# A change to a kernel

A Trainium2 kernel in Tile for eight cores. Each change is traced through the code before it is run; then its result is given, and at the end why.

## The inputs

From the reference program:

~~~python
kernel_name = 'mk_adj_resnorm_d4_adj_r2_22e05a'
~~~

The reference program's inputs, by name, type and shape, before any split over the cores:

~~~text
x: bfloat16 [4096, 128]
adj: bfloat16 [4096, 4096]
L0_gnn_W_self: bfloat16 [128, 128]
L0_gnn_W_neigh: bfloat16 [128, 128]
L1_gnn_kernel: bfloat16 [128, 128]
L1_gnn_bias: bfloat16 [128]
L2_gnn_W1: bfloat16 [128, 128]
L2_gnn_b1: bfloat16 [128]
L2_gnn_W2: bfloat16 [128, 128]
L2_gnn_b2: bfloat16 [128]
L3_gnn_W: bfloat16 [128, 128]
L3_gnn_b: bfloat16 [128]
~~~

## The kernel

This version passes the check below.

~~~python
from concourse import mybir
import concourse.bass as bass
from concourse.masks import make_identity
F32 = mybir.dt.float32
BF = mybir.dt.bfloat16
ALU = mybir.AluOpType
ACTF = mybir.ActivationFunctionType
ET = mybir.EngineType
GROUPS = [list(range(8))]
def input_shard_spec():
    return {"adj": (("core_a", "core_b", "hbm"), None)}
def kernel(tc, ins, outs):
    nc = tc.nc
    out = outs[0]
    x, adj = ins["x"], ins["adj"]
    with tc.sbuf_pool(name="sb", bufs=1) as pool, tc.psum_pool(name="ps", bufs=1) as pp:
        A = [pool.tile([128, 4096], BF, name=f"A{t}") for t in range(4)]
        X = pool.tile([128, 8, 2, 256], BF, name="X")
        own = pool.tile([128, 2, 256], BF, name="own")
        def load_a(t, h):
            u, v = t // 2, t % 2
            src = adj[u * 256:(u + 1) * 256, h * 2048:(h + 1) * 2048].rearrange("(p v) j -> p v j", v=2)
            nc.sync.dma_start(out=A[t][:, h * 2048:(h + 1) * 2048], in_=src[:, v, :])
        load_a(0, 0)
        nc.sync.dma_start(out=X[:], in_=x.rearrange("(r u p v) d -> p r u (v d)", r=8, u=2, p=128))
        load_a(0, 1)
        for t in range(1, 4):
            load_a(t, 0)
            load_a(t, 1)
        names = ["L0_gnn_W_self", "L0_gnn_W_neigh", "L1_gnn_kernel", "L2_gnn_W1", "L2_gnn_W2", "L3_gnn_W"]
        W = {}
        for i, n in enumerate(names):
            W[n] = pool.tile([128, 128], BF, name=n)
            (nc.scalar if i < 2 else nc.gpsimd).dma_start(out=W[n][:], in_=ins[n][:, :])
        pid = nc.gpsimd.partition_id()
        nc.gpsimd.dma_start(out=own[:], in_=x[bass.ds(pid * 512, 512), :].rearrange("(u p v) d -> p u (v d)", u=2, p=128))
        B = {}
        for n in ["L1_gnn_bias", "L2_gnn_b1", "L2_gnn_b2", "L3_gnn_b"]:
            B[n] = pool.tile([1, 128], BF, name=n)
            nc.gpsimd.dma_start(out=B[n][:], in_=ins[n].rearrange("(o d) -> o d", o=1))
        idf = pool.tile([128, 128], F32, name="idf")
        make_identity(nc, idf[:])
        idb = pool.tile([128, 128], BF, name="idb")
        nc.vector.tensor_copy(idb[:], idf[:])
        ones = pool.tile([1, 128], BF, name="ones")
        nc.vector.memset(ones[:], 1.0)
        eps = pool.tile([128, 1], F32, name="eps")
        nc.vector.memset(eps[:], 1e-5)
        warm = pool.tile([128, 512], BF, name="warm")
        nc.vector.memset(warm[:], 0.0)
        AT = pool.tile([128, 16, 512], F32, name="AT")
        ATb = AT[:].bitcast(BF).rearrange("p g (i two) -> p g two i", two=2)
        H = [[pool.tile([128, 8, 128], BF, name=f"H{q}_{t}") for t in range(4)] for q in range(6)]
        junk = pool.tile([128, 2048], BF, name="junk")
        degp = pool.tile([128, 4, 2], F32, name="degp")
        deg = pool.tile([128, 4], F32, name="deg")
        rdeg = pool.tile([128, 4], F32, name="rdeg")
        z2 = pool.tile([128, 4, 128], F32, name="z2")
        tp = [pp.tile([128, 512], F32, name=f"tp{i}") for i in range(3)]
        yps = [pp.tile([128, 512], F32, name=f"y{i}") for i in range(4)]
        misc = pp.tile([128, 512], F32, name="misc")
        def hpiece(q, t):
            if q == 0:
                u, v = t // 2, t % 2
                return lambda r: X[:, r, u, v * 128:(v + 1) * 128]
            return lambda r: H[q - 1][t][:, r, :]
        def mm(q, t, r, b, start, stop):
            u, v = t // 2, t % 2
            nc.tensor.matmul(yps[b][:, 0:128], hpiece(q, t)(r), ATb[:, r * 2 + u, v, b * 128:(b + 1) * 128], start=start, stop=stop)
        def zp(q, t):
            return misc[:, t * 128:(t + 1) * 128] if q == 0 else (tp + [misc])[t][:, 0:128]
        resid = [None] * 4
        with tc.collective(replica_groups=GROUPS, shared_outs=[t[:] for row in H for t in row], sems=24) as cc:
            def send(q, t, src):
                inc = cc.remote_dma_broadcast_einops(H[q][t][:], src[:], remote_sem=cc.sems[q * 4 + t], repeat="R p f -> S p R f")
                cc.wait_inc(cc.sems[q * 4 + t], inc, acquire=[H[q][t][:]])
            WN = ["L0_gnn_W_neigh", "L1_gnn_kernel", "L2_gnn_W1", "L2_gnn_W2", "L3_gnn_W", "L3_gnn_W"]
            BN = [None, "L1_gnn_bias", "L2_gnn_b1", "L2_gnn_b2", "L3_gnn_b", "L3_gnn_b"]
            def copy_y(q, t):
                yt = pool.tile([128, 128], BF, name=f"yt{q}_{t}")
                nc.scalar.copy(yt[:], yps[t][:, 0:128])
                return yt
            def epilogue(q, t, yt):
                z = zp(q, t)
                if BN[q] is not None:
                    nc.tensor.matmul(z, ones[:], B[BN[q]][:], start=True, stop=False)
                nc.tensor.matmul(z, yt[:], W[WN[q]][:], start=BN[q] is None, stop=True)
                o = pool.tile([128, 128], BF, name=f"o{q}_{t}")
                if q == 2:
                    nc.vector.tensor_scalar(out=o[:], in0=z, scalar1=0.0, scalar2=None, op0=ALU.max)
                elif q == 4:
                    nc.scalar.activation(out=o[:], in_=z, func=ACTF.Silu)
                else:
                    s = pool.tile([128, 128], F32, name=f"s{q}_{t}")
                    if q == 0:
                        nc.vector.scalar_tensor_tensor(out=s[:], in0=z, scalar=rdeg[:, t:t + 1], in1=z2[:, t, :], op0=ALU.mult, op1=ALU.add)
                    elif q == 5:
                        g = pool.tile([128, 128], F32, name=f"g{q}_{t}")
                        nc.scalar.activation(out=g[:], in_=z, func=ACTF.Silu)
                        nc.vector.tensor_tensor(out=s[:], in0=g[:], in1=resid[t][:], op=ALU.add)
                    else:
                        nc.vector.scalar_tensor_tensor(out=s[:], in0=z, scalar=0.0, in1=resid[t][:], op0=ALU.max, op1=ALU.add)
                    st = pool.tile([128, 6], F32, name=f"st{q}_{t}")
                    mv = pool.tile([128, 2], F32, name=f"mv{q}_{t}")
                    nc.vector.bn_stats(st[:], s[:])
                    nc.vector.bn_aggr(mv[:], st[:])
                    sd = pool.tile([128, 1], F32, name=f"sd{q}_{t}")
                    nc.scalar.activation(out=sd[:], in_=mv[:, 1:2], func=ACTF.Sqrt, bias=eps[:])
                    nc.vector.reciprocal(out=sd[:], in_=sd[:])
                    nc.vector.tensor_scalar(out=o[:], in0=s[:], scalar1=mv[:, 0:1], scalar2=sd[:], op0=ALU.subtract, op1=ALU.mult)
                    resid[t] = o
                send(q, t, o)
            pending = []
            def tick():
                for e in list(pending):
                    e[0] -= 1
                    if e[0] <= 0:
                        pending.remove(e)
                        e[1]()
            def finish_block(q, t, lag):
                yt = copy_y(q, t)
                pending.append([lag, lambda: epilogue(q, t, yt)])
            with tc.manual_schedule(engines={ET.PE}):
                for k in range(16):
                    nc.tensor.matmul(misc[:], warm[:, 0:128], warm[:], start=True, stop=True)
                n = 0
                def transp(t, g):
                    nonlocal n
                    pt = tp[n % 3]
                    Af = A[t][:].bitcast(F32)
                    for i in range(4):
                        w = g * 4 + i
                        nc.tensor.transpose(pt[:, i * 128:(i + 1) * 128], Af[:, w * 128:(w + 1) * 128], idf[:])
                    dst = AT[:, g * 4:(g + 1) * 4, t * 128:(t + 1) * 128]
                    src = pt[:].rearrange("p (k i) -> p k i", k=4)
                    nc.scalar.copy(dst, src)
                    n += 1
                def degree(t):
                    for h in range(2):
                        nc.vector.tensor_scalar(out=junk[:], in0=A[t][:, h * 2048:(h + 1) * 2048], scalar1=1.0, scalar2=None,
                                                op0=ALU.mult, op1=ALU.add, accum_out=degp[:, t, h:h + 1])
                    nc.vector.tensor_tensor(out=deg[:, t:t + 1], in0=degp[:, t, 0:1], in1=degp[:, t, 1:2], op=ALU.add)
                    nc.vector.tensor_scalar(out=deg[:, t:t + 1], in0=deg[:, t:t + 1], scalar1=1.0, scalar2=None, op0=ALU.max)
                    nc.vector.reciprocal(out=rdeg[:, t:t + 1], in_=deg[:, t:t + 1])
                def mm0(t, g):
                    for i in range(4):
                        ru = g * 4 + i
                        for v in range(2):
                            mm(0, (ru % 2) * 2 + v, ru // 2, t, start=(ru == 0 and v == 0), stop=(ru == 15 and v == 1))
                todo = []
                for t in range(4):
                    degree(t)
                    for g in range(4):
                        transp(t, g)
                        todo.append((t, g))
                        if len(todo) > 2:
                            a = todo.pop(0)
                            mm0(*a)
                            tick()
                            if a[1] == 3:
                                finish_block(0, a[0], 2)
                        if (t, g) == (0, 2):
                            xT = pool.tile([128, 4, 128], BF, name="xT")
                            xTp = misc[:].bitcast(BF)[:, 0:512]
                            for k in range(4):
                                u, v = k // 2, k % 2
                                nc.tensor.transpose(xTp[:, k * 128:(k + 1) * 128], own[:, u, v * 128:(v + 1) * 128], idb[:])
                            nc.vector.tensor_copy(xT[:].rearrange("p k i -> p (k i)"), xTp)
                        if (t, g) == (1, 0):
                            for k in range(4):
                                nc.tensor.matmul(misc[:, k * 128:(k + 1) * 128], xT[:, k, :], W["L0_gnn_W_self"][:], start=True, stop=True)
                            nc.vector.tensor_tensor(out=z2[:].rearrange("p k d -> p (k d)"), in0=misc[:], in1=own[:].rearrange("p u f -> p (u f)"), op=ALU.add)
                for a in todo:
                    mm0(*a)
                    tick()
                    if a[1] == 3:
                        finish_block(0, a[0], 2)
                for q in range(1, 6):
                    order = [(0, -1), (1, 0), (2, 0), (1, 1), (3, 0), (2, 1), (3, 1), (1, 2), (2, 2), (3, 2), (1, 3), (2, 3), (3, 3)]
                    for k, b in order:
                        if b < 0:
                            for r in range(8):
                                for c in range(4):
                                    mm(q, k, r, c, start=(r == 0), stop=False)
                                if r % 2 == 1:
                                    tick()
                        else:
                            for r in range(8):
                                mm(q, k, r, b, start=False, stop=(k == 3 and r == 7))
                            tick()
                        if k == 3:
                            finish_block(q, b, 1)
                while pending:
                    tick()
        for t in range(4):
            u, v = t // 2, t % 2
            dst = out.rearrange("(r u p v) d -> p r u v d", r=8, u=2, p=128)[:, :, u, v, :]
            nc.sync.dma_start(out=dst, in_=H[5][t][:])
~~~

## The check

Each version is built for the chip and then run in the instruction-level simulator with its race detector on. The run must end, and the outputs must be finite and agree with the reference within bounds. A version can fail by a data race, a semaphore race, a deadlock, NaN or inf, wrong values, a read of memory that it has not written, or a refusal by the build. The simulator fills memory that was never written with NaN and refuses most reads of bytes that still belong to an earlier tile. Tile gives a tile its slot at its first write; tiles of one tag take their slots in the order in which the code first writes them, while other ready work may be reordered; a deadlock over slots is found when the kernel is built. The race detector takes semaphore waits and drains, with what follows from them, as order. Queue order serves between TensorE's matmuls and transposes, except in the row-tile case below; on another engine it does not order a compute instruction's write after an earlier compute instruction's read, whatever the distance. It also counts as data races, when nothing orders them, two engines on one PSUM bank and 32-partition quadrant, reads included; two matmuls from different row tiles of one tiling mode into one bank and quadrant; and two Pool instructions in which different Q7 cores both read or both write the same 16 partitions, the cores being counted from each operand's start partition. A wait on an engine's compute instruction covers its earlier compute instructions. Most reads of SBUF or PSUM bytes last written under another tensor's name are refused, padding included.

## Change 1, to the kernel above

~~~diff
--- before.py
+++ after.py
@@ -25,29 +25,28 @@
         nc.sync.dma_start(out=X[:], in_=x.rearrange("(r u p v) d -> p r u (v d)", r=8, u=2, p=128))
         load_a(0, 1)
         for t in range(1, 4):
-            load_a(t, 0)
-            load_a(t, 1)
-        names = ["L0_gnn_W_self", "L0_gnn_W_neigh", "L1_gnn_kernel", "L2_gnn_W1", "L2_gnn_W2", "L3_gnn_W"]
+            u, v = t // 2, t % 2
+            src = adj[u * 256:(u + 1) * 256, :].rearrange("(p v) j -> p v j", v=2)
+            nc.sync.dma_start(out=A[t][:], in_=src[:, v, :])
+        idf = pool.tile([128, 128], F32, name="idf")
+        make_identity(nc, idf[:])
+        warm = pool.tile([128, 512], BF, name="warm")
+        nc.vector.memset(warm[:], 0.0)
+        idb = pool.tile([128, 128], BF, name="idb")
+        nc.vector.tensor_copy(idb[:], idf[:])
+        eps = pool.tile([128, 1], F32, name="eps")
+        nc.vector.memset(eps[:], 1e-5)
+        names = ["L0_gnn_W_neigh", "L0_gnn_W_self", "L1_gnn_kernel", "L2_gnn_W1", "L2_gnn_W2", "L3_gnn_W"]
         W = {}
         for i, n in enumerate(names):
             W[n] = pool.tile([128, 128], BF, name=n)
             (nc.scalar if i < 2 else nc.gpsimd).dma_start(out=W[n][:], in_=ins[n][:, :])
-        pid = nc.gpsimd.partition_id()
-        nc.gpsimd.dma_start(out=own[:], in_=x[bass.ds(pid * 512, 512), :].rearrange("(u p v) d -> p u (v d)", u=2, p=128))
         B = {}
         for n in ["L1_gnn_bias", "L2_gnn_b1", "L2_gnn_b2", "L3_gnn_b"]:
-            B[n] = pool.tile([1, 128], BF, name=n)
-            nc.gpsimd.dma_start(out=B[n][:], in_=ins[n].rearrange("(o d) -> o d", o=1))
-        idf = pool.tile([128, 128], F32, name="idf")
-        make_identity(nc, idf[:])
-        idb = pool.tile([128, 128], BF, name="idb")
-        nc.vector.tensor_copy(idb[:], idf[:])
-        ones = pool.tile([1, 128], BF, name="ones")
-        nc.vector.memset(ones[:], 1.0)
-        eps = pool.tile([128, 1], F32, name="eps")
-        nc.vector.memset(eps[:], 1e-5)
-        warm = pool.tile([128, 512], BF, name="warm")
-        nc.vector.memset(warm[:], 0.0)
+            B[n] = pool.tile([128, 128], BF, name=n)
+            nc.gpsimd.dma_start(out=B[n][:], in_=ins[n].rearrange("(o d) -> o d", o=1).broadcast_to([128, 128]))
+        pid = nc.vector.partition_id()
+        nc.vector.tensor_copy(own[:], X[:, bass.ds(pid, 1), :, :].rearrange("p o u f -> p (o u) f"))
         AT = pool.tile([128, 16, 512], F32, name="AT")
         ATb = AT[:].bitcast(BF).rearrange("p g (i two) -> p g two i", two=2)
         H = [[pool.tile([128, 8, 128], BF, name=f"H{q}_{t}") for t in range(4)] for q in range(6)]
@@ -83,7 +82,7 @@
             def epilogue(q, t, yt):
                 z = zp(q, t)
                 if BN[q] is not None:
-                    nc.tensor.matmul(z, ones[:], B[BN[q]][:], start=True, stop=False)
+                    nc.tensor.matmul(z, idb[:], B[BN[q]][:], start=True, stop=False)
                 nc.tensor.matmul(z, yt[:], W[WN[q]][:], start=BN[q] is None, stop=True)
                 o = pool.tile([128, 128], BF, name=f"o{q}_{t}")
                 if q == 2:
@@ -105,8 +104,11 @@
                     nc.vector.bn_stats(st[:], s[:])
                     nc.vector.bn_aggr(mv[:], st[:])
                     sd = pool.tile([128, 1], F32, name=f"sd{q}_{t}")
-                    nc.scalar.activation(out=sd[:], in_=mv[:, 1:2], func=ACTF.Sqrt, bias=eps[:])
-                    nc.vector.reciprocal(out=sd[:], in_=sd[:])
+                    if q == 5:
+                        nc.gpsimd.tensor_scalar(out=sd[:], in0=mv[:, 1:2], scalar1=1e-5, scalar2=-0.5, op0=ALU.add, op1=ALU.pow)
+                    else:
+                        nc.scalar.activation(out=sd[:], in_=mv[:, 1:2], func=ACTF.Sqrt, bias=eps[:])
+                        nc.vector.reciprocal(out=sd[:], in_=sd[:])
                     nc.vector.tensor_scalar(out=o[:], in0=s[:], scalar1=mv[:, 0:1], scalar2=sd[:], op0=ALU.subtract, op1=ALU.mult)
                     resid[t] = o
                 send(q, t, o)
@@ -179,11 +181,10 @@
                     order = [(0, -1), (1, 0), (2, 0), (1, 1), (3, 0), (2, 1), (3, 1), (1, 2), (2, 2), (3, 2), (1, 3), (2, 3), (3, 3)]
                     for k, b in order:
                         if b < 0:
-                            for r in range(8):
-                                for c in range(4):
+                            for c in range(4):
+                                for r in range(8):
                                     mm(q, k, r, c, start=(r == 0), stop=False)
-                                if r % 2 == 1:
-                                    tick()
+                                tick()
                         else:
                             for r in range(8):
                                 mm(q, k, r, b, start=False, stop=(k == 3 and r == 7))
~~~

### Trace

1. The diff, in order.
 - A[1..3] load by one DMA each, not two; A[0] keeps `load_a`.
 - idf, idb, warm and eps move ahead of the weights; `ones` goes.
 - The first two weight names swap.
 - `own` comes from X by a Vector copy at a register offset, not from DRAM.
 - The four biases become [128,128] tiles filled by a broadcast DMA.
 - The bias matmul takes `idb` as stationary operand.
 - For q == 5, `sd` comes from one GpSimd `tensor_scalar` (add, pow).
 - In layers 1 to 5 the (0,-1) step loops c outside r, with a tick per c.

2. Loads. For t = 1, u = 0 and v = 1: `adj[0:256, :]` viewed "(p v) j -> p v j" is [128,2,4096], and `src[:, 1, :]` is [128,4096], matching `A[t][:]`. For t = 3, u = 1 and v = 1, rows 256 to 511. The two old halves covered columns 0:2048 and 2048:4096 of the same rows, so the bytes agree. Could the new outer names u, v and src leak into a helper? `load_a`, `hpiece` and `mm` each assign their own u and v, and the final output loop reassigns them. No leak.

3. Does anything still use `ones`? Its one reader was the bias matmul, which now reads `idb[:]`. idf is filled by `make_identity` before `nc.vector.tensor_copy(idb[:], idf[:])`, and Tile places that cross-engine wait. The readers of idb are the xT transposes and the epilogues, all later in the code. The moved memsets touch only their own tiles. Both swapped weights still have i < 2, so both stay on the scalar queue, and the dictionary is keyed by name.

4. Does `own` hold the same rows? X is loaded by "(r u p v) d -> p r u (v d)" with r=8, u=2, p=128, so v=2 and X[p,r,u,v*128+d] = x[r*512+u*256+p*2+v, d]. The old DMA took rows pid*512 onward as "(u p v) d -> p u (v d)", giving own[p,u,v*128+d] = x[pid*512+u*256+p*2+v, d]. With r = pid the two are equal. For pid 0 the element offset is 0, for pid 3 it is 1536, for pid 7 it is 3584, and 3584+512 = 4096 is exactly the row length.
 The slice is [128,1,2,256]. The stride of o is 2*256 = 512, so o and u merge. The result [128,2,256] matches `own[:]`. Partitions come from dim 0 and every later step stays inside the row, which is the form the Trainium skill's SBUF page demands. Offsets are multiples of 1024 bytes, aligned for bf16. The register now belongs to Vector, the engine of the copy that uses it. The copy depends on the X DMA, and own's readers (xT transposes, z2 add) follow it. Closed.

5. Bias. `ins[n].rearrange("(o d) -> o d", o=1).broadcast_to([128, 128])` repeats 128 elements over 128 partitions. The DMA page allows a repeating source and forbids only a repeating destination; the destination names each element once. There is no cast, BF to BF.
 The matmul was ones[1,128].T @ B[1,128]; it is now idb.T @ B with K = 128, so z[i,d] = B[i,d] = bias[d]. Both write [128,128] with start=True, stop=False, and the weight matmul follows at once with start False. Does another start in that bank fall between? The two matmuls are adjacent on PE, whose order is fixed by `manual_schedule`, and zp gives tp[t] or misc, a bank apiece for q >= 1. No. Space: a [1,128] bf16 tile already reserved 256 bytes on every partition, so B costs the same and `ones` frees some.

6. GpSimd `sd`. (var + 1e-5)^-0.5 equals the reciprocal of Sqrt(var + eps). Operands: mv[:,1:2] and sd[:], both F32 in SBUF, so the rule that GpSimd cannot touch PSUM is not met; z stays with Scalar. mv is written by `bn_aggr` on Vector and sd is read by Vector, both cross-engine dependencies that Tile tracks. Each sd{q}_{t} and mv{q}_{t} has its own name and bufs=1, so no slot is reused. Is there a Q7 overlap? Both operands start at partition 0, so core k reads and writes partitions 16k to 16k+15, as any other Pool work here starting at 0 does. The variance is nonnegative, so the base of pow is at least 1e-5 and no NaN arises. For q = 0, 1 and 3 the Sqrt path is unchanged. The Trainium skill does not say whether GpSimd takes pow; nothing printed forbids it.
 Could the Pool instruction block a send for ever? epilogue(5,t) needs bn_aggr, then sd, then o, then the send. No printed input to it comes from a later block's wait, and every core runs the same order.

7. Reordered (0,-1) loop. Old: for r, for c. New: c=0 r=0..7, tick, c=1, tick, c=2, tick, c=3, tick. Each yps[c] is its own bank, starts at r == 0 and is left open with stop False; (1,c), (2,c) and (3,c) continue it. The 32 matmuls are the same and the ticks still number four.

8. Does an epilogue now come too late for a wait ahead of it on PE? Layer q-1 ends with (3,0) finishing block 0, lag 1; (2,1) ticks, running epilogue 0. (3,1) ticks with pending empty, then finishes block 1, which (1,2) runs. (3,2) finishes block 2, which (1,3) runs. (3,3) finishes block 3. In layer q the c=0 matmuls need H[q-1][0] only, sent by epilogue 0, already on every core's PE stream. The first tick then issues epilogue(q-1,3). Its H[q-1][3] is first needed at (3,0), well after. No cycle.
 Layer 0 has lag 2: block 3 is finished after the last mm0, so the tick after c=0 leaves 1 and the tick after c=1 runs epilogue(0,3), ahead of (3,0) in q=1. Block 2 finishes at a=(2,3) and the next ticks (3,0) and (3,1) run it. After q=5, `while pending: tick()` drains block 3.

9. Does c=3 overwrite yps[3] before it is copied? `copy_y(q-1,3)` is emitted inside `finish_block`, before layer q's matmuls; Tile makes the Scalar read precede the PE write to that bank. The same holds for yps[0], copied far earlier. The inserted epilogue writes misc, not any yps bank, so the open groups keep their bits.

10. Weighing. Shapes, bytes, accumulation groups and PE order all close. The riskiest new access is the register-indexed Vector read of X; the line `X[:, bass.ds(pid, 1), :, :].rearrange("p o u f -> p (o u) f")` closes it, with matching strides and an offset inside the row. What remains is a possible build objection to pow on GpSimd or to a builder call, which no printed line supports. The forecast is a pass.

Verdict before the run: it passes the check (chance of passing: 86 in 100).

### Result

The version was refused by the build.

~~~text
AssertionError: tensor_scalar on nc.gpsimd: op0=add and op1=pow must each be one of bypass, add, subtract, mult, max, min, is_equal, is_gt, is_ge, is_le, is_lt, the Pool engine's TENSOR_SCALAR op set (neuron-cc: NCC_IXCG966 "Instruction engine check failed (Pool)"; a bit-vector op pair is a Vector-engine-only form there, NCC_IBIR766). not_equal and the bit-vector ops run on nc.vector.tensor_scalar; divide, pow, mod and abs_max on neither engine's tensor_scalar
~~~

## Trying a fix

The message refuses `tensor_scalar` on `nc.gpsimd` with op0=add and op1=pow: both ops must be in the Pool set it lists, which holds add but not pow. The line is the `q == 5` branch that the change added, with `scalar1=1e-5` and `scalar2=-0.5`. It is built at the first `epilogue(5, t, yt)`, so no run took place. Step 6 raised pow on GpSimd as a doubt and let it stand. Moving the call to Vector would not help, since the message excludes pow from both engines' `tensor_scalar`. A repair has to supply (var + 1e-5)^-0.5 by other operations. The `else` arm does that with `Sqrt`, bias `eps` and `reciprocal`, as in the passing kernel, so layer 5 takes that path too. This is the only pow and the only printed GpSimd `tensor_scalar`.

~~~diff
--- before.py
+++ after.py
@@ -105,9 +105,6 @@
                     nc.vector.bn_aggr(mv[:], st[:])
                     sd = pool.tile([128, 1], F32, name=f"sd{q}_{t}")
-                    if q == 5:
-                        nc.gpsimd.tensor_scalar(out=sd[:], in0=mv[:, 1:2], scalar1=1e-5, scalar2=-0.5, op0=ALU.add, op1=ALU.pow)
-                    else:
-                        nc.scalar.activation(out=sd[:], in_=mv[:, 1:2], func=ACTF.Sqrt, bias=eps[:])
-                        nc.vector.reciprocal(out=sd[:], in_=sd[:])
+                    nc.scalar.activation(out=sd[:], in_=mv[:, 1:2], func=ACTF.Sqrt, bias=eps[:])
+                    nc.vector.reciprocal(out=sd[:], in_=sd[:])
                     nc.vector.tensor_scalar(out=o[:], in0=s[:], scalar1=mv[:, 0:1], scalar2=sd[:], op0=ALU.subtract, op1=ALU.mult)
                     resid[t] = o
~~~

All four layer-5 blocks now use the pair that layers 0, 1 and 3 use, so no pow is left to refuse. `eps` is still allocated and filled, and no tile is added. The register slice of X and the bias broadcasts were built before the refused line, so those calls were accepted. What the refusal could still hide is a fault in lowering, a race or a value from them, or from the reordered `(0, -1)` loop. That is a small risk. Chance of passing: 90 in 100.

The patched version passed the check.

The run confirms that the refused line was the fault and that the rest of change 1 passes together, though no hunk was tested alone; the patched version was not run on a chip. The patch cures the fault and adds no order beyond the passing kernel's. It gives up one part of the change, layer 5's `sd` without a Scalar `Sqrt`. The code shows no other place to mend.

## Why change 1 failed

Each op of a `tensor_scalar` must belong to the op set of the engine that issues it; the build's message is the source of that rule. The message names only the two ops and the engine, so nothing in it turns on operands, shapes or ordering. Before the change, the `Sqrt` activation and `nc.vector.reciprocal` formed the same quantity without any power op.

On a chip. The build refuses this version, so no program exists and nothing reaches a chip.

The trace in hindsight. Step 6 went wrong. It examined the right line for memory, ordering, Q7 partitions and numeric value, then wrote "nothing printed forbids it" and passed on. The legality of the op for that instruction on that engine was assumed from silence. Step 10 named the same doubt, "a possible build objection to pow on GpSimd", and set it aside, ranking the register-indexed read of X as riskier.

The printed code gave grounds for more doubt. Every `tensor_scalar` elsewhere uses only `mult`, `add`, `max` or `subtract`, and the passing kernel forms the same quantity with two instructions on two other engines. `ALU.pow` appears nowhere else. That is a warning, not a proof; the op set itself appears only in the message.

Deciding points that hold are the `own` offsets up to 3584 + 512 = 4096 in step 4, the four ticks in step 7 and the epilogue positions in step 8. The patched version keeps the lines that those steps examine.

To carry over. When a change fuses arithmetic into one `tensor_scalar`, check op0 and op1 each against the op set of that instruction on that engine: `pow` is refused there on both Pool and Vector.
